# A change to a kernel

A Trainium2 kernel in raw Bass. Each change is traced through the code before it is run; then its result is given, and at the end why.

## The inputs

From the reference program:

~~~python
kernel_name = 'mk_vit_tower_cls_d1_tok_img1024_r4_543267'
~~~

The reference program's inputs, by name, type and shape:

~~~text
x: float32 [32, 3, 96, 96]
cls_tok: float32 [1, 1, 256]
L0_tok_cls_token: float32 [1, 1, 256]
L0_tok_cls_pos_embedding: float32 [1, 1, 256]
L0_tok_ln1_g: float32 [768]
L0_tok_ln1_b: float32 [768]
L0_tok_W: float32 [768, 256]
L0_tok_bias: float32 [256]
L0_tok_ln2_g: float32 [256]
L0_tok_ln2_b: float32 [256]
L0_attn_W: float32 [768, 256]
L0_attn_b: float32 [768]
L0_ffn_centroids: float32 [8, 256]
L0_ffn_ln_g: float32 [8, 256]
L0_ffn_ln_b: float32 [8, 256]
L0_ffn_w1: float32 [8, 1024, 256]
L0_ffn_b1: float32 [8, 1024]
L0_ffn_w2: float32 [8, 256, 1024]
L0_ffn_b2: float32 [8, 256]
~~~

## The kernel

This version passes the check below. Parts that the changes do not touch are left out, as marked.

~~~python
from contextlib import ExitStack
import numpy as np
import concourse.bass as bass
from concourse import mybir
F32 = mybir.dt.float32
F16 = mybir.dt.float16
I32 = mybir.dt.int32
ALU = mybir.AluOpType
ACT = mybir.ActivationFunctionType
AX = mybir.AxisListType
IMAGES, CHANNELS, SIDE, PATCH = 32, 3, 96, 16
GRID = SIDE // PATCH
PATCHES = GRID * GRID
PATCH_DIM = CHANNELS * PATCH * PATCH
D = 256
HEADS, HEAD_DIM = 16, 16
EXPERTS, HIDDEN = 8, 1024
EPS = 1e-5
TEMPERATURE = 10000.0
P = 128
T = PATCHES + 2
PER_TILE = 3
TT = PER_TILE * T
TP = PER_TILE * PATCHES
TILES = -(-IMAGES // PER_TILE)
LAST_IMAGES = IMAGES - (TILES - 1) * PER_TILE
TOKENS = IMAGES * T
KX = PATCH_DIM // P
KD = D // P
KF = HIDDEN // P
HC = P // HEAD_DIM
GROUPS = -(-HEADS // PER_TILE)
VW = HEAD_DIM + 1
MASKED = -1e30
SLOT_TILES = (TOKENS - EXPERTS) // P + EXPERTS
ROW = 2 * D + 8
NO_TOKEN = 4096.0
RING = 3
_WIDTHS = [("ident", P), ("before", P), ("iota", P), ("head_of_row", HC), ("head_in_stack", HEADS),
# ... lines 40 to 42 left out
COLS = {}
# ... lines 44 to 47 left out
TABLE = _at
def attention_tower(nc, x, tok_add, tok_add2, tok_gain, ln1_gb, tok_w, tok_bias, wqk, wv, bqk, bv,
                    centroids, expert_cols, expert_b2, w1, w2, table, out):
    rows_dram = nc.dram_tensor("token_rows", (TOKENS, ROW), F32)
    values_dram = nc.dram_tensor("value_rows", (TILES * TT, D), F32)
    with ExitStack() as ctx:
        def sb(name, shape, dt=F32):
            return ctx.enter_context(nc.sbuf_tensor(name, shape, dt))
        def sem(name):
            return ctx.enter_context(nc.semaphore(name))
# ... lines 58 to 63 left out
        aff_all = sb("aff_all", [P, TILES, EXPERTS])
        phase_a = ExitStack()
        def sa(name, shape, dt=F32):
            return phase_a.enter_context(nc.sbuf_tensor(name, shape, dt))
        tokw = sa("tokw", [P, KX, D])
        tok_row = sa("tok_row", [TT, D])
        gain = sa("gain", [TT, D])
        shift = sa("shift", [TT, D])
        ln1 = sa("ln1", [P, 2, KX])
        wqk_sb = sa("wqk_sb", [P, KD, 2 * D])
        wv_sb = sa("wv_sb", [P, KD, D])
        bqk_sb = sa("bqk_sb", [P, 4])
        bv_sb = sa("bv_sb", [TT, D])
        xin = sa("xin", [TP, 2, PATCH_DIM])
        xT = sa("xT", [P, KX, TT])
        z = sa("z", [TT, D])
        h = sa("h", [TT, D])
# ... lines 81 to 89 left out
        prob = sa("prob", [TT, HEADS, T])
        probT = sa("probT", [TT, GROUPS, PER_TILE * (TT + T)])
        h1 = sa("h1", [TT, D])
        shift2 = h1
# ... lines 94 to 113 left out
        through = sb("through", [P, EXPERTS, TILES])
# ... lines 115 to 141 left out
        ps = ctx.enter_context(nc.psum_tensor("ps", [P, 8, 512], F32))
        def c(name, n=P):
            a, w = COLS[name]
            return tab[0:n, a:a + w]
        ident = c("ident")
        def bank(n, width, parts=P, banks=1):
            return ps[0:parts, n:n + banks, :].rearrange("p b n -> p (b n)")[:, 0:width]
        p_xT = ps[:, 0:2, 0:3 * TP]
        p_z = bank(2, D, TT)
        p_hT = bank(3, KD * TT)
        p_v = ps[0:TT, 3, KD * TT:KD * TT + D]
        p_qk = bank(4, 4 * TT)
        p_o = bank(5, HEADS * VW, TT)
        p_aff = ps[0:TT, 4, 4 * TT:4 * TT + EXPERTS]
        p_xnT = ps[:, 5, HEADS * VW:HEADS * VW + KD * TT]
        p_s = ps[0:TT, 6:8, 0:HC * T]
        p_pT = [ps[0:TT, 6, 0:4 * TT], ps[0:TT, 7, 0:2 * TT]]
        p_count = bank(2, 2 * EXPERTS * TILES)
        p_slot = bank(4, SLOT_TILES)
        p_zT = bank(0, KD * P)
        p_hidT = bank(1, KF * P, P, 2)
        p_down = bank(7, D)
        s_table = sem("table_loaded")
        s_embed_w = sem("embedding_weights_loaded")
        s_rows = sem("token_rows_loaded")
        s_attn_w = sem("attention_weights_loaded")
        s_expert_c = sem("expert_consts_loaded")
        s_b2 = sem("expert_b2_loaded")
        s_w = sem("experts_loaded")
        s_set = sem("buffers_set")
        s_bq = sem("query_bias_scaled")
        s_shift = sem("shift_ready")
        s_x = [sem("x_loaded_even"), sem("x_loaded_odd")]
        s_xstat = sem("x_stats")
        s_xmv = sem("x_moments")
        s_xn = sem("x_normalised")
        s_xTp = sem("x_transposed")
        s_xT = sem("xT_ready")
        s_zp = sem("z_summed")
        s_z = sem("z_ready")
        s_zstat = sem("z_stats")
        s_zmv = sem("z_moments")
        s_zn = sem("z_normalised")
        s_zg = sem("z_scaled")
        s_h = sem("h_ready")
        s_hstat = sem("h_stats")
        s_hmv = sem("h_moments")
        s_hn = sem("h_normalised")
        s_hb = sem("h_plus_bv")
        s_hTp = sem("h_transposed")
        s_hT = sem("hT_ready")
        s_qkp = sem("qk_projected")
        s_q = sem("q_ready")
        s_k = sem("k_ready")
        s_kblk = sem("k_blocks_ready")
        s_vp = sem("v_projected")
        s_values = sem("values_kept")
        s_vput = sem("values_in_dram")
        s_vstack = sem("values_stacked")
        s_v = sem("v_blocks_ready")
        s_sp = sem("scores_summed")
        s_sm = sem("scores_masked")
        s_smax = sem("score_max")
        s_sub = sem("scores_shifted")
        s_exp = sem("exp_done")
        s_pTp = sem("probs_transposed")
        s_pT = sem("probT_ready")
        s_o = sem("attention_summed")
# ... lines 210 to 221 left out
        s_affp = sem("affinity_summed")
        s_aff = sem("affinity_kept")
        s_amax = sem("affinity_max")
        s_aexp = sem("alpha_exp")
# ... lines 226 to 231 left out
        SETS = 5 + 2 + PER_TILE
        LN_X, LN_Z, LN_H, LN_H1, LN_XN = range(5)
        def in_loop(t):
            return not isinstance(t, int)
        def above_zero(count):
            return in_loop(count) or count > 0
        def at(q, b, k):
            return q + (b + k) // 2, (b + k) % 2
        def exists(q, b, k=0):
            return in_loop(q) or 0 <= 2 * q + b + k < TILES
        def last(t):
            return not in_loop(t) and t == TILES - 1
        PAIRS = (1, (TILES - 3) // 2)
        SLOT_RINGS = (1, (SLOT_TILES - RING) // RING)
        r_dve = sem("routing_step")
        s_hot = sem("onehot_ready")
        s_count = sem("counts_summed")
        s_rowhot = sem("slot_hots_ready")
        s_slotp = sem("slots_summed")
        s_route = sem("gather_indices_ready")
        s_expert = sem("tile_experts_ready")
        s_gather = [sem(f"rows_gathered_{n}") for n in range(RING)]
        s_scatter = [sem(f"rows_scattered_{n}") for n in range(RING)]
        s_cur = sem("expert_columns_ready")
        s_zTp = sem("zn_transposed")
        s_zTe = sem("zT_ready")
        s_w1cur = sem("expert_w1_ready")
        s_b2cur = sem("expert_b2_ready")
        s_up = sem("up_summed")
        s_relu = sem("hidden_relu")
        s_down = sem("down_summed")
        s_y1 = sem("y_plus_b2")
        s_y = sem("y_ready")
        block = ctx.enter_context(nc.Block())
        @block.sync
        def _(sp):
            def load_x(q, b):
                t = 2 * q + b
                if above_zero(t - 1):
                    sp.wait_ge(s_xTp, t - 1)
                n = LAST_IMAGES * PATCHES if last(t) else TP
                sp.dma_start(xin[0:n, b, :], x[bass.ds(t * TP, n), :]).then_inc(s_x[b], 16)
            def stack_values(q, b):
                t = 2 * q + b
                tile_rows = values_dram[bass.ds(t * TT, TT), :]
                sp.wait_ge(s_values, t + 1)
                sp.dma_start(tile_rows, values[:, :]).then_inc(s_vput, 16)
                sp.wait_ge(s_vput, 16 * (t + 1))
                if above_zero(t):
                    sp.wait_ge(s_v, t)
                for r in range(PER_TILE):
                    sp.dma_start(vstack[r * T:(r + 1) * T, :, :],
                                 tile_rows.rearrange("(i k) d -> k i d", i=PER_TILE)).then_inc(s_vstack, 16)
            def store_rows(q, b):
                t = 2 * q + b
                sp.wait_ge(s_row, t + 1)
                sp.wait_ge(s_base, t + 1)
                sp.wait_ge(s_alpha, t + 1)
                n = LAST_IMAGES * T if last(t) else TT
                sp.dma_start(rows_dram[bass.ds(t * TT, n), :], rowbuf[0:n, b, :]).then_inc(s_stored[b], 16)
            def step(q, b):
                stack_values(q, b)
                if exists(q, b, 3):
                    load_x(*at(q, b, 3))
                if exists(q, b, -2):
                    store_rows(*at(q, b, -2))
            load_x(0, 0)
            sp.dma_start(tok_row[:, :], tok_bias.partition_broadcast(TT)).then_inc(s_rows, 16)
            sp.dma_start(gain[:, :], tok_gain).then_inc(s_rows, 16)
            sp.dma_start(shift[:, :], tok_add).then_inc(s_rows, 16)
            sp.dma_start(shift2[:, :], tok_add2).then_inc(s_rows, 16)
            load_x(0, 1)
            sp.dma_start(wqk_sb[:, :, :].rearrange("p c n -> p (c n)"), wqk).then_inc(s_attn_w, 16)
            sp.dma_start(bqk_sb[:, :], bqk).then_inc(s_attn_w, 16)
            sp.dma_start(wv_sb[:, :, :].rearrange("p c n -> p (c n)"), wv).then_inc(s_attn_w, 16)
            sp.dma_start(bv_sb[:, :], bv.partition_broadcast(TT)).then_inc(s_attn_w, 16)
            load_x(1, 0)
            sp.dma_start(cent_sb[:, :, :].rearrange("p c n -> p (c n)"), centroids).then_inc(s_expert_c, 16)
            sp.dma_start(cols_sb[:, :, :].rearrange("p e n -> p (e n)"), expert_cols).then_inc(s_expert_c, 16)
            step(0, 0)
            step(0, 1)
            step(1, 0)
            with sp.Fori(PAIRS[0], PAIRS[1] - 1) as j:
                step(j, 1)
                step(j + 1, 0)
            for t in range(2 * PAIRS[1] - 1, TILES):
                step(t // 2, t % 2)
            sp.wait_ge(s_zp, TILES)
            sp.wait_ge(s_zg, TILES)
            sp.dma_start(b2_sb[:, :, :].rearrange("p e n -> p (e n)"), expert_b2.partition_broadcast(P)).then_inc(s_b2, 16)
            for t in (TILES - 2, TILES - 1):
                store_rows(t // 2, t % 2)
        @block.gpsimd
        def _(pool):
            def inv_std(n, moments, t, parts=TT):
                pool.wait_ge(moments, t + 1)
                nc.gpsimd.tensor_tensor(var_eps[0:parts, n:n + 1], mv[0:parts, n, 1:2], eps_col[0:parts, :],
                                        ALU.add).then_inc(s_var[n], 1)
                pool.wait_ge(s_var[n], t + 1)
                nc.gpsimd.tensor_tensor(rstd[0:parts, n:n + 1], var_eps[0:parts, n:n + 1], half_col[0:parts, :],
                                        ALU.pow).then_inc(s_rstd[n], 1)
            def key_blocks(q, b, ch):
                t = 2 * q + b
                pool.wait_ge(s_k, t + 1)
                if above_zero(t):
                    pool.wait_ge(s_sp, t)
                for i in range(PER_TILE):
                    ins = nc.gpsimd.tensor_tensor(
                        kblk[:, ch, i, :, :],
                        kT[:, ch, i * T:(i + 1) * T].unsqueeze(1).to_broadcast([P, HC, T]),
                        c("head_of_row").unsqueeze(2).to_broadcast([P, HC, T]), ALU.mult)
                ins.then_inc(s_kblk, 1)
            def base(q, b):
                pool.wait_ge(s_x2, 2 * q + b + 1)
                if above_zero(q):
                    pool.wait_ge(s_stored[b], 16 * q)
                nc.gpsimd.tensor_tensor(rowbuf[:, b, D:2 * D], h1[:, :], xn[:, :], ALU.add).then_inc(s_base, 1)
            def value_bias(q, b):
                t = 2 * q + b
                pool.wait_ge(s_h, t + 1)
                if above_zero(t - 1):
                    pool.wait_ge(s_h1, t - 1)
                nc.gpsimd.tensor_tensor(hb[:, b, :], h[:, :], bv_sb[:, :], ALU.add).then_inc(s_hb, 1)
            def value_blocks(q, b):
                t = 2 * q + b
                pool.wait_ge(s_vstack, 16 * PER_TILE * (t + 1))
                if above_zero(t):
                    pool.wait_ge(s_o, t)
                nc.gpsimd.tensor_tensor(
                    vblk[:, :, :, 0:HEAD_DIM], vstack[:, :, :].rearrange("p i (a d) -> p i a d", a=HEADS),
                    c("head_in_stack", TT).unsqueeze(1).unsqueeze(3).to_broadcast([TT, PER_TILE, HEADS, HEAD_DIM]),
                    ALU.mult).then_inc(s_v, 1)
            nc.gpsimd.memset(eps_col[:], EPS).then_inc(s_set, 1)
            nc.gpsimd.memset(half_col[:], -0.5).then_inc(s_set, 1)
            nc.gpsimd.memset(xT[:], 0.0).then_inc(s_set, 1)
            nc.gpsimd.memset(qT[:], 0.0).then_inc(s_set, 1)
            nc.gpsimd.memset(probT[:], 0.0).then_inc(s_set, 1)
# ... lines 369 to 377 left out
            def step(q, b):
                t = 2 * q + b
                key_blocks(q, b, 0)
                if exists(q, b, 2):
                    inv_std(LN_X, s_xmv, t + 2, TP)
                if exists(q, b, 1):
                    inv_std(LN_H, s_hmv, t + 1)
                key_blocks(q, b, 1)
                if exists(q, b, 1):
                    value_bias(*at(q, b, 1))
                if exists(q, b, -1):
                    inv_std(LN_H1, s_h1mv, t - 1)
                value_blocks(q, b)
                if exists(q, b, -1):
                    inv_std(LN_XN, s_x2mv, t - 1)
                    base(*at(q, b, -1))
                if exists(q, b, 2):
                    inv_std(LN_Z, s_zmv, t + 2)
# ... lines 396 to 403 left out
            inv_std(LN_H1, s_h1mv, TILES - 1)
            inv_std(LN_XN, s_x2mv, TILES - 1)
            base((TILES - 1) // 2, (TILES - 1) % 2)
            pool.wait_ge(s_stored[0], 16 * -(-TILES // 2))
            pool.wait_ge(s_stored[1], 16 * (TILES // 2))
            def gather(t):
                if above_zero(t - RING + 1):
                    pool.wait_ge(s_y, t - RING + 1)
                nc.gpsimd.indirect_dma_start(
                    rows[:, t % RING, :], None, rows_dram[:, :],
                    bass.IndirectOffsetOnAxis(ap=gather_all[:, t:t + 1], axis=0)).then_inc(s_gather[t % RING], 16)
            pool.wait_ge(s_route, 1)
            for t in range(RING):
                gather(t)
            pool.wait_ge(s_expert, 1)
            for t in range(SLOT_TILES):
                if t + RING < SLOT_TILES:
                    gather(t + RING)
                pool.wait_ge(s_y, t + 1)
                nc.gpsimd.indirect_dma_start(
                    out, bass.IndirectOffsetOnAxis(ap=scatter_all[:, t:t + 1], axis=0), yout[:, t % RING, :], None,
                    bounds_check=TOKENS - 1, oob_is_err=False).then_inc(s_scatter[t % RING], 16)
            for u in range(RING):
                pool.wait_ge(s_scatter[u], 16 * len(range(u, SLOT_TILES, RING)))
        @block.scalar
        def _(act):
            act.dma_start(tab[:, :], table).then_inc(s_table, 16)
            act.dma_start(tokw[:, :, :].rearrange("p c n -> p (c n)"), tok_w).then_inc(s_embed_w, 16)
            act.dma_start(ln1[:, :, :].rearrange("p a c -> p (a c)"), ln1_gb).then_inc(s_embed_w, 16)
            def x_out(t):
                act.wait_ge(s_xTp, t + 1)
                if above_zero(t):
                    act.wait_ge(s_zp, t)
                for k in range(KX):
                    ins = nc.scalar.activation(
                        xT[:, k, :].rearrange("p (i k) -> p i k", i=PER_TILE)[:, :, 2:T],
                        p_xT[:, k // 3, (k % 3) * TP:(k % 3 + 1) * TP].rearrange("p (i k) -> p i k", i=PER_TILE),
                        ACT.Identity, bias=ln1[:, 1, k:k + 1], scale=ln1[:, 0, k:k + 1])
                ins.then_inc(s_xT, 1)
            def h_out(t):
                act.wait_ge(s_hTp, t + 1)
                if above_zero(t):
                    act.wait_ge(s_vp, t)
                ins = nc.scalar.activation(hT[:, :, :].rearrange("p c n -> p (c n)"), p_hT, ACT.Copy)
                ins.then_inc(s_hT, 1)
            def k_out(t):
                act.wait_ge(s_qkp, t + 1)
                if above_zero(t):
                    act.wait_ge(s_kblk, KD * t)
                for ch in range(KD):
                    ins = nc.scalar.activation(kT[:, ch, :], p_qk[:, (KD + ch) * TT:(KD + ch + 1) * TT],
                                               ACT.Identity, bias=bqk_sb[:, KD + ch:KD + ch + 1])
                ins.then_inc(s_k, 1)
            def q_out(t):
                if above_zero(t):
                    act.wait_ge(s_sp, t)
                blocks = qT[:, :, :].rearrange("p c (i s) -> p c i s", i=PER_TILE)[:, :, :, 0:T]
                for ch in range(KD):
                    ins = nc.scalar.activation(
                        blocks[:, ch], p_qk[:, ch * TT:(ch + 1) * TT].rearrange("p (i k) -> p i k", i=PER_TILE),
                        ACT.Identity, bias=bqk_sb[:, ch:ch + 1], scale=float(HEAD_DIM) ** -0.5)
                ins.then_inc(s_q, 1)
            def values_out(t):
                act.wait_ge(s_vp, t + 1)
                if above_zero(t):
                    act.wait_ge(s_vput, 16 * t)
                nc.scalar.activation(values[:, :], p_v, ACT.Copy).then_inc(s_values, 1)
            def load_expert(e):
                act.dma_start(w1_sb[:, bass.ds(e, 1), :, :].rearrange("p e c n -> p (e c n)"),
                              w1[bass.ds(e * P, P), :]).then_inc(s_w, 16)
                act.dma_start(w2_sb[:, bass.ds(e, 1), :, :].rearrange("p e c n -> p (e c n)"),
                              w2[bass.ds(e * P, P), :]).then_inc(s_w, 16)
            def exps(t):
                act.wait_ge(s_sub, t + 1)
                nc.scalar.activation(prob[:, :, :], prob[:, :, :], ACT.Exp).then_inc(s_exp, 1)
            def prob_out(t):
                act.wait_ge(s_pTp, t + 1)
                if above_zero(t):
                    act.wait_ge(s_o, t)
                blocks = probT[:, :, :].rearrange("p g (i s) -> p g i s", i=PER_TILE)[:, :, :, 0:T]
                nc.scalar.activation(blocks[:, 0:4], p_pT[0].rearrange("p (g i k) -> p g i k", g=4, i=PER_TILE), ACT.Copy)
                nc.scalar.activation(blocks[:, 4], p_pT[1][:, 0:TT].rearrange("p (i k) -> p i k", i=PER_TILE), ACT.Copy)
                nc.scalar.activation(blocks[0:T, 5], p_pT[1][0:T, TT:2 * TT].rearrange("p (i k) -> p i k", i=PER_TILE),
                                     ACT.Copy).then_inc(s_pT, 1)
            def xn_out(t):
                act.wait_ge(s_xnTp, t + 1)
                if above_zero(t):
                    act.wait_ge(s_affp, t)
                nc.scalar.activation(xnT[:, :, :].rearrange("p c n -> p (c n)"), p_xnT, ACT.Copy).then_inc(s_xnT, 1)
            def alpha_exp(t):
                act.wait_ge(s_amax, t + 1)
                nc.scalar.activation(aexp[:, :], amax[:, :], ACT.Exp, scale=-1.0).then_inc(s_aexp, 1)
            act.wait_ge(s_set, SETS)
            nc.scalar.activation(smax[:, 0:1], half_col[:, :], ACT.Exp)
            act.wait_ge(s_embed_w, 16 * 2)
            x_out(0)
            x_out(1)
            h_out(0)
            act.wait_ge(s_attn_w, 16 * 4)
            act.wait_ge(s_bq, 1)
            def step(q, b):
                t = 2 * q + b
                k_out(t)
                if exists(q, b, -1):
                    prob_out(t - 1)
                if exists(q, b, -2):
                    xn_out(t - 2)
                q_out(t)
                values_out(t)
                if exists(q, b, 2):
                    x_out(t + 2)
                if exists(q, b, -2):
                    alpha_exp(t - 2)
                if exists(q, b, 1):
                    h_out(t + 1)
                exps(t)
                if in_loop(t) or t < EXPERTS:
                    load_expert(t)
            step(0, 0)
            step(0, 1)
            step(1, 0)
            with act.Fori(PAIRS[0], PAIRS[1] - 1) as j:
                step(j, 1)
                step(j + 1, 0)
            for t in range(2 * PAIRS[1] - 1, TILES):
                step(t // 2, t % 2)
            xn_out(TILES - 2)
            prob_out(TILES - 1)
            alpha_exp(TILES - 2)
            xn_out(TILES - 1)
            alpha_exp(TILES - 1)
            def slot_step(j, u):
                t = RING * j + u
                act.wait_ge(s_up, KF * t + KF // 2)
                act.wait_ge(s_cur, t + 1)
                if above_zero(t - RING + 1):
                    act.wait_ge(s_down, t - RING + 1)
                for k in range(KF):
                    if k == KF // 2:
                        act.wait_ge(s_up, KF * (t + 1))
                    nc.scalar.activation(hidT[:, u, k, :], p_hidT[:, k * P:(k + 1) * P], ACT.Relu,
                                         bias=cur[:, u, 2 * KD + k:2 * KD + k + 1]).then_inc(s_relu, 1)
            for u in range(RING):
                slot_step(0, u)
            with act.Fori(*SLOT_RINGS) as j:
                for u in range(RING):
                    slot_step(j, u)
            for t in range(SLOT_RINGS[1] * RING, SLOT_TILES):
                slot_step(t // RING, t % RING)
        @block.tensor
        def _(pe):
            def x_turn(t, b):
                pe.wait_ge(s_xn, t + 1)
                if above_zero(t):
                    pe.wait_ge(s_xT, t)
                for k in range(KX):
                    ins = nc.tensor.transpose(p_xT[:, k // 3, (k % 3) * TP:(k % 3 + 1) * TP],
                                              xin[:, b, k * P:(k + 1) * P], ident[0:TP, 0:TP])
                ins.then_inc(s_xTp, 1)
            def embed(t):
                pe.wait_ge(s_xT, t + 1)
                if above_zero(t):
                    pe.wait_ge(s_z, t)
                for k in range(KX):
                    ins = nc.tensor.matmul(p_z, xT[:, k, :], tokw[:, k, :], start=k == 0, stop=k == KX - 1)
                ins.then_inc(s_zp, 1)
            def h_turn(t):
                pe.wait_ge(s_hn, t + 1)
                if above_zero(t):
                    pe.wait_ge(s_hT, t)
                    pe.wait_ge(s_values, t)
                for k in range(KD):
                    ins = nc.tensor.transpose(p_hT[:, k * TT:(k + 1) * TT], hn[:, k * P:(k + 1) * P], ident[0:TT, 0:TT])
                ins.then_inc(s_hTp, 1)
            def project_qk(t):
                pe.wait_ge(s_hT, t + 1)
                if above_zero(t):
                    pe.wait_ge(s_q, t)
                    pe.wait_ge(s_k, t)
                if above_zero(t - 2):
                    pe.wait_ge(s_aff, t - 2)
                for m in range(2 * KD):
                    for k in range(KD):
                        ins = nc.tensor.matmul(p_qk[:, m * TT:(m + 1) * TT], wqk_sb[:, k, m * P:(m + 1) * P],
                                               hT[:, k, :], start=k == 0, stop=k == KD - 1)
                ins.then_inc(s_qkp, 1)
            def project_v(t):
                for k in range(KD):
                    ins = nc.tensor.matmul(p_v, hT[:, k, :], wv_sb[:, k, :], start=k == 0, stop=k == KD - 1)
                ins.then_inc(s_vp, 1)
            def scores(t, ch):
                if ch == 0:
                    pe.wait_ge(s_q, t + 1)
                    if above_zero(t):
                        pe.wait_ge(s_pT, t)
                pe.wait_ge(s_kblk, KD * t + ch + 1)
                for i in range(PER_TILE):
                    ins = nc.tensor.matmul(p_s[:, ch, :], qT[:, ch, i * TT:(i + 1) * TT],
                                           kblk[:, ch, i, :, :].rearrange("p a k -> p (a k)"),
                                           start=i == 0, stop=i == PER_TILE - 1)
                if ch == KD - 1:
                    ins.then_inc(s_sp, 1)
            def prob_turn(t):
                pe.wait_ge(s_exp, t + 1)
                flat = prob[:, :, :].rearrange("p a k -> p (a k)")
                for g in range(GROUPS):
                    n = min(TT, HEADS * T - g * TT)
                    ins = nc.tensor.transpose(p_pT[g // 4][0:n, (g % 4) * TT:(g % 4 + 1) * TT],
                                              flat[:, g * TT:g * TT + n], ident[0:TT, 0:TT])
                ins.then_inc(s_pTp, 1)
            def attend(t, groups=range(GROUPS)):
                if groups[0] == 0:
                    pe.wait_ge(s_pT, t + 1)
                    pe.wait_ge(s_v, t + 1)
                    if above_zero(t):
                        pe.wait_ge(s_on, t)
                        pe.wait_ge(s_xnT, t)
                for g in groups:
                    heads = min(PER_TILE, HEADS - g * PER_TILE)
                    rows_g = heads * T
                    for i in range(PER_TILE):
                        ins = nc.tensor.matmul(
                            p_o[:, g * PER_TILE * VW:(g * PER_TILE + heads) * VW],
                            probT[0:rows_g, g, i * TT:(i + 1) * TT],
                            vblk[0:rows_g, i, g * PER_TILE:g * PER_TILE + heads, :].rearrange("p a v -> p (a v)"),
                            start=i == 0, stop=i == PER_TILE - 1)
                if g == GROUPS - 1:
                    ins.then_inc(s_o, 1)
            def xn_turn(t):
                pe.wait_ge(s_x2, t + 1)
                for k in range(KD):
                    ins = nc.tensor.transpose(p_xnT[:, k * TT:(k + 1) * TT], xn[:, k * P:(k + 1) * P], ident[0:TT, 0:TT])
                ins.then_inc(s_xnTp, 1)
            def affinity(t):
                pe.wait_ge(s_xnT, t + 1)
                for k in range(KD):
                    ins = nc.tensor.matmul(p_aff, xnT[:, k, :], cent_sb[:, k, :], start=k == 0, stop=k == KD - 1)
                ins.then_inc(s_affp, 1)
            pe.wait_ge(s_set, SETS)
            pe.wait_ge(s_table, 16)
            x_turn(0, 0)
            pe.wait_ge(s_embed_w, 16 * 2)
            embed(0)
            x_turn(1, 1)
            embed(1)
            h_turn(0)
            pe.wait_ge(s_attn_w, 16 * 4)
            pe.wait_ge(s_expert_c, 16 * 2)
            def step(q, b):
                t = 2 * q + b
                project_qk(t)
                if exists(q, b, -2):
                    xn_turn(t - 2)
                if exists(q, b, -1):
                    prob_turn(t - 1)
                project_v(t)
                if exists(q, b, -1):
                    attend(t - 1, range(GROUPS // 2))
                scores(t, 0)
                if exists(q, b, -2):
                    affinity(t - 2)
                if exists(q, b, 2):
                    x_turn(t + 2, b)
                if exists(q, b, -1):
                    attend(t - 1, range(GROUPS // 2, GROUPS))
                scores(t, 1)
                if exists(q, b, 1):
                    h_turn(t + 1)
                if exists(q, b, 2):
                    embed(t + 2)
            step(0, 0)
            step(0, 1)
            step(1, 0)
            with pe.Fori(*PAIRS) as j:
                step(j, 1)
                step(j + 1, 0)
            for t in range(2 * PAIRS[1] + 1, TILES):
                step(t // 2, t % 2)
            xn_turn(TILES - 2)
            prob_turn(TILES - 1)
            affinity(TILES - 2)
            attend(TILES - 1)
            xn_turn(TILES - 1)
            pe.wait_ge(s_aff, TILES - 1)
            affinity(TILES - 1)
            ET = EXPERTS * TILES
            hot = onehot[0:TT, :, :].rearrange("p e t -> p (e t)")
            pe.wait_ge(s_hot, 1)
            nc.tensor.matmul(p_count[0:TT, 0:ET], c("before", TT)[:, 0:TT], hot, start=True, stop=True)
            nc.tensor.matmul(p_count[:, ET:2 * ET], ones[0:TT, :], hot, start=True, stop=True).then_inc(s_count, 1)
            for t in range(TILES):
                pe.wait_ge(s_rowhot, t + 1)
                ins = nc.tensor.matmul(p_slot, row_hot[0:TT, t, :], tile_token[0:TT, t, :],
                                       start=t == 0, stop=t == TILES - 1)
            ins.then_inc(s_slotp, 1)
            def zn_turn(j, u):
                t = RING * j + u
                pe.wait_ge(s_gather[u], 16 * (j + 1))
                if above_zero(t):
                    pe.wait_ge(s_zTe, t)
                for k in range(KD):
                    ins = nc.tensor.transpose(p_zT[:, k * P:(k + 1) * P], rows[:, u, k * P:(k + 1) * P], ident)
                ins.then_inc(s_zTp, 1)
            def up(t, u):
                pe.wait_ge(s_zTe, t + 1)
                pe.wait_ge(s_w1cur, t + 1)
                for m in range(KF):
                    if m % (KF // 2) == 0 and above_zero(KF * t):
                        pe.wait_ge(s_relu, KF * (t - 1) + m + KF // 2)
                    for k in range(KD):
                        ins = nc.tensor.matmul(p_hidT[:, m * P:(m + 1) * P], w1_cur[:, u, k, m * P:(m + 1) * P],
                                               zT[:, u, k, :], start=k == 0, stop=k == KD - 1)
                    ins.then_inc(s_up, 1)
            def down(t, u, e, ks):
                for k in ks:
                    if k == 0 and above_zero(t):
                        pe.wait_ge(s_y1, t)
                    pe.wait_ge(s_relu, KF * t + k + 1)
                    ins = nc.tensor.matmul(p_down, hidT[:, u, k, :],
                                           w2_sb[:, bass.ds(e, 1), k, :].rearrange("p e n -> p (e n)"),
                                           start=k == 0, stop=k == KF - 1)
                if k == KF - 1:
                    ins.then_inc(s_down, 1)
# ... lines 727 to 731 left out
            def slot_step(j, u):
                t = RING * j + u
                e = pe.value_load(expert[0:1, bass.ds(t, 1)], min_val=0, max_val=EXPERTS - 1)
                if in_loop(t) or t + 1 < SLOT_TILES:
                    up(t + 1, (u + 1) % RING)
                down(t, u, e, range(KF // 2))
                if in_loop(t) or t + 2 < SLOT_TILES:
                    zn_turn(j + (u + 2) // RING, (u + 2) % RING)
                down(t, u, e, range(KF // 2, KF))
# ... lines 741 to 748 left out
        def _(dve):
            def moments(n, s_stat, s_mv, t, pieces, parts=TT):
                for i, piece in enumerate(pieces):
                    ins = nc.vector.bn_stats(stats[0:parts, n, i, :], piece)
                ins.then_inc(s_stat, 1)
                dve.wait_ge(s_stat, t + 1)
                dve.sem_inc(s_passed_dve, 1)
                nc.vector.bn_aggr(mv[0:parts, n, :],
                                  stats[0:parts, n, 0:len(pieces), :].rearrange("p a s -> p (a s)")).then_inc(s_mv, 1)
            def normalise(to, source, n, t, parts=TT):
                dve.wait_ge(s_rstd[n], t + 1)
                return nc.vector.tensor_scalar(to, source, mv[0:parts, n, 0:1], rstd[0:parts, n:n + 1],
                                               ALU.subtract, ALU.mult)
            def x_moments(q, b):
                dve.wait_ge(s_x[b], 16 * (q + 1))
                half = PATCH_DIM // 2
                moments(LN_X, s_xstat, s_xmv, 2 * q + b, [xin[:, b, 0:half], xin[:, b, half:PATCH_DIM]], TP)
            def x_norm(t, b):
                normalise(xin[:, b, :], xin[:, b, :], LN_X, t, TP).then_inc(s_xn, 1)
            def z_moments(t):
                dve.wait_ge(s_zp, t + 1)
                nc.vector.tensor_tensor(z[:, :], p_z, tok_row[:, :], ALU.add).then_inc(s_z, 1)
                dve.wait_ge(s_z, t + 1)
                moments(LN_Z, s_zstat, s_zmv, t, [z[:, :]])
            def h_moments(t):
                normalise(z[:, :], z[:, :], LN_Z, t).then_inc(s_zn, 1)
                dve.wait_ge(s_zn, t + 1)
                nc.vector.tensor_tensor(z[:, :], z[:, :], gain[:, :], ALU.mult).then_inc(s_zg, 1)
                dve.wait_ge(s_zg, t + 1)
                if above_zero(t):
                    dve.wait_ge(s_hb, t)
                nc.vector.tensor_tensor(h[:, :], z[:, :], shift[:, :], ALU.add).then_inc(s_h, 1)
                dve.wait_ge(s_h, t + 1)
                moments(LN_H, s_hstat, s_hmv, t, [h[:, :]])
            def h_norm(t):
                if above_zero(t):
                    dve.wait_ge(s_hTp, t)
                normalise(hn[:, :], h[:, :], LN_H, t).then_inc(s_hn, 1)
            def softmax_in(t):
                dve.wait_ge(s_sp, t + 1)
                if above_zero(t):
                    dve.wait_ge(s_pTp, t)
                nc.vector.tensor_tensor(
                    prob[:, :, :].rearrange("p (c a) k -> p c a k", c=KD), p_s.rearrange("p c (a k) -> p c a k", a=HC),
                    c("causal", TT).unsqueeze(1).unsqueeze(1).to_broadcast([TT, KD, HC, T]), ALU.add).then_inc(s_sm, 1)
                dve.wait_ge(s_sm, t + 1)
                nc.vector.tensor_reduce(smax[:, :], prob[:, :, :], AX.X, ALU.max).then_inc(s_smax, 1)
                dve.wait_ge(s_smax, t + 1)
                nc.vector.tensor_tensor(prob[:, :, :], prob[:, :, :],
                                        smax[:, :].unsqueeze(2).to_broadcast([TT, HEADS, T]),
                                        ALU.subtract).then_inc(s_sub, 1)
            def h1_moments(t, b):
                dve.wait_ge(s_o, t + 1)
                o = p_o.rearrange("p (a v) -> p a v", a=HEADS)
                nc.vector.reciprocal(srec[:, :], o[:, :, HEAD_DIM]).then_inc(s_rec, 1)
                dve.wait_ge(s_rec, t + 1)
                if above_zero(t):
                    dve.wait_ge(s_base, t)
                nc.vector.tensor_tensor(h1[:, :].rearrange("p (a d) -> p a d", a=HEADS), o[:, :, 0:HEAD_DIM],
                                        srec[:, :].unsqueeze(2).to_broadcast([TT, HEADS, HEAD_DIM]),
                                        ALU.mult).then_inc(s_on, 1)
                dve.wait_ge(s_on, t + 1)
                dve.wait_ge(s_hb, t + 1)
                nc.vector.tensor_tensor(h1[:, :], h1[:, :], hb[:, b, :], ALU.add).then_inc(s_h1, 1)
                dve.wait_ge(s_h1, t + 1)
                moments(LN_H1, s_h1stat, s_h1mv, t, [h1[:, :]])
            def xn_moments(t):
                if above_zero(t):
                    dve.wait_ge(s_xnTp, t)
                if above_zero(t):
                    dve.wait_ge(s_base, t)
                normalise(xn[:, :], h1[:, :], LN_H1, t).then_inc(s_x2, 1)
                dve.wait_ge(s_x2, t + 1)
                moments(LN_XN, s_x2stat, s_x2mv, t, [xn[:, :]])
            def zn_row(q, b):
                if above_zero(q):
                    dve.wait_ge(s_stored[b], 16 * q)
                normalise(rowbuf[:, b, 0:D], xn[:, :], LN_XN, 2 * q + b).then_inc(s_row, 1)
            def keep_affinity(t):
                dve.wait_ge(s_affp, t + 1)
                nc.vector.tensor_reduce(amax[:, :], p_aff, AX.X, ALU.max).then_inc(s_amax, 1)
                nc.vector.tensor_copy(aff_all[0:TT, bass.ds(t, 1), :].rearrange("p t e -> p (t e)"), p_aff)\
                    .then_inc(s_aff, 1)
            def alpha(t, b):
                dve.wait_ge(s_aexp, t + 1)
                nc.vector.tensor_scalar(ainc[:, :], aexp[:, :], 1.0, None, ALU.add).then_inc(s_ainc, 1)
                dve.wait_ge(s_ainc, t + 1)
                nc.vector.reciprocal(rowbuf[:, b, 2 * D:2 * D + 1], ainc[:, :]).then_inc(s_alpha, 1)
# ... lines 837 to 839 left out
            for i in range(PER_TILE):
                nc.vector.tensor_copy(vblk[:, i, :, HEAD_DIM], c("head_in_stack", TT)).then_inc(s_set, 1)
            dve.wait_ge(s_set, SETS)
            x_moments(0, 0)
            x_norm(0, 0)
            x_moments(0, 1)
            x_norm(1, 1)
            dve.wait_ge(s_rows, 16 * 4)
            nc.vector.tensor_tensor(shift[:, :], shift[:, :], shift2[:, :], ALU.add).then_inc(s_shift, 1)
            dve.wait_ge(s_attn_w, 16 * 4)
            nc.vector.tensor_scalar(bqk_sb[:, 0:KD], bqk_sb[:, 0:KD], float(HEAD_DIM) ** -0.5, None, ALU.mult)\
                .then_inc(s_bq, 1)
            dve.wait_ge(s_shift, 1)
            z_moments(0)
            h_moments(0)
            h_norm(0)
            z_moments(1)
            dve.wait_ge(s_expert_c, 16 * 2)
            def step(q, b):
                t = 2 * q + b
                if exists(q, b, 2):
                    x_moments(*at(q, b, 2))
                if exists(q, b, 1):
                    h_moments(t + 1)
                if exists(q, b, 2):
                    x_norm(t + 2, b)
                if exists(q, b, 1):
                    h_norm(t + 1)
                if exists(q, b, -2):
                    keep_affinity(t - 2)
                if exists(q, b, -1):
                    h1_moments(t - 1, 1 - b)
                softmax_in(t)
                if exists(q, b, -1):
                    xn_moments(t - 1)
                if exists(q, b, -2):
                    alpha(t - 2, b)
                if exists(q, b, 2):
                    z_moments(t + 2)
                if exists(q, b, -1):
                    zn_row(*at(q, b, -1))
            step(0, 0)
            step(0, 1)
            step(1, 0)
            with dve.Fori(*PAIRS) as j:
                step(j, 1)
                step(j + 1, 0)
            for t in range(2 * PAIRS[1] + 1, TILES):
                step(t // 2, t % 2)
            end = TILES - 1
            keep_affinity(end - 1)
            alpha(end - 1, 1 - end % 2)
            h1_moments(end, end % 2)
            xn_moments(end)
            zn_row(end // 2, end % 2)
            keep_affinity(end)
            alpha(end, end % 2)
            steps = [0]
            def beside(ins):
                steps[0] += 1
                ins.then_inc(r_dve, 1)
            def then(ins):
                beside(ins)
                dve.wait_ge(r_dve, steps[0])
            def wide(ap, shape, *axes):
                for a in axes:
                    ap = ap.unsqueeze(a)
                return ap.to_broadcast(shape)
            ET = EXPERTS * TILES
            aff = aff_all[0:TT, :, :]
            te = [TT, TILES, EXPERTS]
            et = [TT, EXPERTS, TILES]
            then(nc.vector.tensor_reduce(r_max[0:TT, :], aff, AX.X, ALU.max))
            then(nc.vector.tensor_tensor(r_val[0:TT], aff, wide(r_max[0:TT, :], te, 2), ALU.is_ge))
            then(nc.vector.tensor_tensor(r_val[0:TT], r_val[0:TT], wide(c("rank", TT), te, 1), ALU.mult))
            then(nc.vector.tensor_reduce(r_first[0:TT, :], r_val[0:TT], AX.X, ALU.max))
            then(nc.vector.tensor_tensor(r_val[0:TT], r_val[0:TT], wide(r_first[0:TT, :], te, 2), ALU.is_equal))
            nc.vector.tensor_tensor(onehot[0:TT].rearrange("p e t -> p t e"), r_val[0:TT],
                                    wide(c("live", TT), te, 2), ALU.mult).then_inc(s_hot, 1)
            dve.wait_ge(s_count, 1)
            then(nc.vector.tensor_copy(tot[:, :, :].rearrange("p e t -> p (e t)"), p_count[:, ET:2 * ET]))
            then(nc.vector.tensor_tensor_scan(through[:, :, :].rearrange("p e t -> p (e t)"), c("restart"),
                                              tot[:, :, :].rearrange("p e t -> p (e t)"), 0.0, ALU.mult, ALU.add))
            shape = [P, EXPERTS, TOKENS // P + 1]
            beside(nc.vector.tensor_tensor(r_cmp[:, :, :], through[:, :, TILES - 1].unsqueeze(2).to_broadcast(shape),
                                           wide(c("gt_slots"), shape, 1), ALU.is_gt))
            then(nc.vector.tensor_tensor(place[0:TT], through[0:TT], tot[0:TT], ALU.subtract))
            beside(nc.vector.tensor_reduce(n_tiles[:, :], r_cmp[:, :, :], AX.X, ALU.add))
            then(nc.vector.tensor_tensor(place[0:TT], place[0:TT],
                                         p_count[0:TT, 0:ET].rearrange("p (e t) -> p e t", e=EXPERTS), ALU.add))
            then(nc.vector.tensor_tensor_scan(tile_end[:, :], ones[:, 0:EXPERTS], n_tiles[:, :], 0.0,
                                              ALU.mult, ALU.add))
            then(nc.vector.tensor_tensor(tile_start[:, :], tile_end[:, :], n_tiles[:, :], ALU.subtract))
            then(nc.vector.scalar_tensor_tensor(place[0:TT], wide(tile_start[0:TT, :], et, 2), float(P), place[0:TT],
                                                ALU.mult, ALU.add))
            then(nc.vector.tensor_tensor(place[0:TT], place[0:TT], onehot[0:TT], ALU.mult))
            then(nc.vector.tensor_reduce(pos[0:TT, :], place[0:TT].rearrange("p e t -> p t e"), AX.X, ALU.add))
            shape = [TT, TILES, SLOT_TILES - 1]
            then(nc.vector.tensor_tensor(r_ge[0:TT], wide(pos[0:TT, :], shape, 2), wide(c("ge_slots", TT), shape, 1),
                                         ALU.is_ge))
            then(nc.vector.tensor_reduce(slot_tile[0:TT, :], r_ge[0:TT], AX.X, ALU.add))
            beside(nc.vector.scalar_tensor_tensor(slot_row[0:TT, :], slot_tile[0:TT, :], -float(P), pos[0:TT, :],
                                                  ALU.mult, ALU.add))
            shape = [TT, TILES, SLOT_TILES]
            then(nc.vector.tensor_tensor(tile_hot[0:TT], wide(slot_tile[0:TT, :], shape, 2),
                                         wide(c("tile_no", TT), shape, 1), ALU.is_equal))
            beside(nc.vector.tensor_tensor(tile_token[0:TT], tile_hot[0:TT], wide(c("token", TT), shape, 2), ALU.mult))
            for t in range(TILES):
                nc.vector.tensor_scalar(row_hot[0:TT, t, :], c("iota", TT), slot_row[0:TT, t:t + 1], None,
                                              ALU.is_equal).then_inc(s_rowhot, 1)
# ... lines 950 to 971 left out
            def z_out(t, u):
                dve.wait_ge(s_zTp, t + 1)
                dve.wait_ge(s_cur, t + 1)
                if above_zero(t - RING + 1):
                    dve.wait_ge(s_up, KF * (t - RING + 1))
                for k in range(KD):
                    ins = nc.vector.tensor_scalar(zT[:, u, k, :], p_zT[:, k * P:(k + 1) * P], cur[:, u, k:k + 1],
                                                  cur[:, u, KD + k:KD + k + 1], ALU.mult, ALU.add)
                ins.then_inc(s_zTe, 1)
# ... lines 981 to 1000 left out
            def slot_step(j, u):
                t = RING * j + u
                if in_loop(t) or t + 2 < SLOT_TILES:
                    z_out(t + 2, (u + 2) % RING)
                finish(j, u)
                if in_loop(t) or t + RING < SLOT_TILES:
                    columns(j + 1, u)
# ... lines 1008 to 1014 left out
def _table():
    t = np.zeros((P, TABLE), np.float32)
    p = np.arange(P)[:, None]
    def put(name, value):
        a, w = COLS[name]
        t[:, a:a + w] = value
# ... lines 1021 to 1033 left out
    put("restart", np.tile(np.arange(TILES) > 0, EXPERTS))
    return t
def _positions():
    ys, xs = np.meshgrid(np.arange(GRID), np.arange(GRID), indexing="ij")
    omega = np.arange(D // 4, dtype=np.float32) / np.float32(D // 4 - 1)
    omega = (np.float32(1.0) / np.float32(TEMPERATURE) ** omega).astype(np.float32)
    ys = ys.reshape(-1)[:, None].astype(np.float32) * omega
    xs = xs.reshape(-1)[:, None].astype(np.float32) * omega
    return np.concatenate([np.sin(xs), np.cos(xs), np.sin(ys), np.cos(ys)], axis=1).astype(np.float32)
def _chunks(a):
    return np.ascontiguousarray(a.reshape(-1, P, a.shape[-1]).transpose(1, 0, 2).reshape(P, -1))
def kernel(x, cls_tok, L0_tok_cls_token, L0_tok_cls_pos_embedding, L0_tok_ln1_g, L0_tok_ln1_b, L0_tok_W,
# ... lines 1046 to 1051 left out
    def row(a):
        return np.asarray(a).reshape(1, -1)
    def image_rows(first, second, patch):
        patch = np.broadcast_to(patch, (PATCHES, D))
        return np.tile(np.concatenate([first, second, patch]), (PER_TILE, 1))
# ... lines 1057 to 1063 left out
    inputs = {
# ... lines 1065 to 1067 left out
        "tok_gain": image_rows(none, none, row(L0_tok_ln2_g)),
        "ln1_gb": np.concatenate([np.asarray(L0_tok_ln1_g), np.asarray(L0_tok_ln1_b)]).reshape(2 * KX, P).T,
        "tok_w": _chunks(np.asarray(L0_tok_W)),
        "tok_bias": np.asarray(L0_tok_bias).reshape(D),
# ... lines 1072 to 1084 left out
    for name, a in inputs.items():
        a = np.ascontiguousarray(a)
        arrays[f"in_{name}"] = a
        aps[name] = nc.dram_tensor(f"in_{name}", a.shape, mybir.dt.from_np(a.dtype), kind="ExternalInput").ap()
    out = nc.dram_tensor("out", (TOKENS, D), F32, kind="ExternalOutput").ap()
# ... lines 1090 to 1093 left out
~~~

## The check

Each version is built for the chip and then run in the instruction-level simulator with its race detector on. The run must end, and the outputs must be finite and agree with the reference within bounds. A version can fail by a data race, a semaphore race, a deadlock, NaN or inf, wrong values, a read of memory that it has not written, or a refusal by the build. The simulator fills memory that was never written with NaN and refuses most reads of bytes that still belong to an earlier tile.

## Change 1, to the kernel above

~~~diff
--- before.py
+++ after.py
@@ -175,8 +175,8 @@
         s_xstat = sem("x_stats")
         s_xmv = sem("x_moments")
         s_xn = sem("x_normalised")
-        s_xTp = sem("x_transposed")
-        s_xT = sem("xT_ready")
+        s_xTp = sem("x_halves_transposed")
+        s_xT = sem("xT_chunks_ready")
         s_zp = sem("z_summed")
         s_z = sem("z_ready")
         s_zstat = sem("z_stats")
@@ -268,7 +268,7 @@
             def load_x(q, b):
                 t = 2 * q + b
                 if above_zero(t - 1):
-                    sp.wait_ge(s_xTp, t - 1)
+                    sp.wait_ge(s_xTp, 2 * (t - 1))
                 n = LAST_IMAGES * PATCHES if last(t) else TP
                 sp.dma_start(xin[0:n, b, :], x[bass.ds(t * TP, n), :]).then_inc(s_x[b], 16)
             def stack_values(q, b):
@@ -335,7 +335,7 @@
                 pool.wait_ge(s_k, t + 1)
                 if above_zero(t):
                     pool.wait_ge(s_sp, t)
-                for i in range(PER_TILE):
+                for i in range(LAST_IMAGES if last(t) else PER_TILE):
                     ins = nc.gpsimd.tensor_tensor(
                         kblk[:, ch, i, :, :],
                         kT[:, ch, i * T:(i + 1) * T].unsqueeze(1).to_broadcast([P, HC, T]),
@@ -431,15 +431,15 @@
             act.dma_start(tokw[:, :, :].rearrange("p c n -> p (c n)"), tok_w).then_inc(s_embed_w, 16)
             act.dma_start(ln1[:, :, :].rearrange("p a c -> p (a c)"), ln1_gb).then_inc(s_embed_w, 16)
             def x_out(t):
-                act.wait_ge(s_xTp, t + 1)
                 if above_zero(t):
                     act.wait_ge(s_zp, t)
                 for k in range(KX):
-                    ins = nc.scalar.activation(
+                    if k % 3 == 0:
+                        act.wait_ge(s_xTp, 2 * t + k // 3 + 1)
+                    nc.scalar.activation(
                         xT[:, k, :].rearrange("p (i k) -> p i k", i=PER_TILE)[:, :, 2:T],
                         p_xT[:, k // 3, (k % 3) * TP:(k % 3 + 1) * TP].rearrange("p (i k) -> p i k", i=PER_TILE),
-                        ACT.Identity, bias=ln1[:, 1, k:k + 1], scale=ln1[:, 0, k:k + 1])
-                ins.then_inc(s_xT, 1)
+                        ACT.Identity, bias=ln1[:, 1, k:k + 1], scale=ln1[:, 0, k:k + 1]).then_inc(s_xT, 1)
             def h_out(t):
                 act.wait_ge(s_hTp, t + 1)
                 if above_zero(t):
@@ -504,10 +504,10 @@
             def step(q, b):
                 t = 2 * q + b
                 k_out(t)
+                if exists(q, b, -2):
+                    xn_out(t - 2)
                 if exists(q, b, -1):
                     prob_out(t - 1)
-                if exists(q, b, -2):
-                    xn_out(t - 2)
                 q_out(t)
                 values_out(t)
                 if exists(q, b, 2):
@@ -555,16 +555,17 @@
             def x_turn(t, b):
                 pe.wait_ge(s_xn, t + 1)
                 if above_zero(t):
-                    pe.wait_ge(s_xT, t)
+                    pe.wait_ge(s_xT, KX * t)
                 for k in range(KX):
                     ins = nc.tensor.transpose(p_xT[:, k // 3, (k % 3) * TP:(k % 3 + 1) * TP],
                                               xin[:, b, k * P:(k + 1) * P], ident[0:TP, 0:TP])
-                ins.then_inc(s_xTp, 1)
+                    if k % 3 == 2:
+                        ins.then_inc(s_xTp, 1)
             def embed(t):
-                pe.wait_ge(s_xT, t + 1)
                 if above_zero(t):
                     pe.wait_ge(s_z, t)
                 for k in range(KX):
+                    pe.wait_ge(s_xT, KX * t + k + 1)
                     ins = nc.tensor.matmul(p_z, xT[:, k, :], tokw[:, k, :], start=k == 0, stop=k == KX - 1)
                 ins.then_inc(s_zp, 1)
             def h_turn(t):
@@ -597,10 +598,11 @@
                     if above_zero(t):
                         pe.wait_ge(s_pT, t)
                 pe.wait_ge(s_kblk, KD * t + ch + 1)
-                for i in range(PER_TILE):
+                images = LAST_IMAGES if last(t) else PER_TILE
+                for i in range(images):
                     ins = nc.tensor.matmul(p_s[:, ch, :], qT[:, ch, i * TT:(i + 1) * TT],
                                            kblk[:, ch, i, :, :].rearrange("p a k -> p (a k)"),
-                                           start=i == 0, stop=i == PER_TILE - 1)
+                                           start=i == 0, stop=i == images - 1)
                 if ch == KD - 1:
                     ins.then_inc(s_sp, 1)
             def prob_turn(t):
@@ -664,9 +666,13 @@
                     affinity(t - 2)
                 if exists(q, b, 2):
                     x_turn(t + 2, b)
-                if exists(q, b, -1):
+                if last(t):
+                    scores(t, 1)
                     attend(t - 1, range(GROUPS // 2, GROUPS))
-                scores(t, 1)
+                else:
+                    if exists(q, b, -1):
+                        attend(t - 1, range(GROUPS // 2, GROUPS))
+                    scores(t, 1)
                 if exists(q, b, 1):
                     h_turn(t + 1)
                 if exists(q, b, 2):
@@ -867,9 +873,12 @@
                     h_norm(t + 1)
                 if exists(q, b, -2):
                     keep_affinity(t - 2)
+                if last(t):
+                    softmax_in(t)
                 if exists(q, b, -1):
                     h1_moments(t - 1, 1 - b)
-                softmax_in(t)
+                if not last(t):
+                    softmax_in(t)
                 if exists(q, b, -1):
                     xn_moments(t - 1)
                 if exists(q, b, -2):
@@ -893,7 +902,6 @@
             xn_moments(end)
             zn_row(end // 2, end % 2)
             keep_affinity(end)
-            alpha(end, end % 2)
             steps = [0]
             def beside(ins):
                 steps[0] += 1
@@ -909,6 +917,7 @@
             aff = aff_all[0:TT, :, :]
             te = [TT, TILES, EXPERTS]
             et = [TT, EXPERTS, TILES]
+            dve.wait_ge(s_aff, TILES)
             then(nc.vector.tensor_reduce(r_max[0:TT, :], aff, AX.X, ALU.max))
             then(nc.vector.tensor_tensor(r_val[0:TT], aff, wide(r_max[0:TT, :], te, 2), ALU.is_ge))
             then(nc.vector.tensor_tensor(r_val[0:TT], r_val[0:TT], wide(c("rank", TT), te, 1), ALU.mult))
@@ -916,6 +925,7 @@
             then(nc.vector.tensor_tensor(r_val[0:TT], r_val[0:TT], wide(r_first[0:TT, :], te, 2), ALU.is_equal))
             nc.vector.tensor_tensor(onehot[0:TT].rearrange("p e t -> p t e"), r_val[0:TT],
                                     wide(c("live", TT), te, 2), ALU.mult).then_inc(s_hot, 1)
+            alpha(end, end % 2)
             dve.wait_ge(s_count, 1)
             then(nc.vector.tensor_copy(tot[:, :, :].rearrange("p e t -> p (e t)"), p_count[:, ET:2 * ET]))
             then(nc.vector.tensor_tensor_scan(through[:, :, :].rearrange("p e t -> p (e t)"), c("restart"),
~~~

### Trace

1. The diff, hunk by hunk.
- `s_xTp` and `s_xT` are renamed and change unit: halves and chunks.
- `load_x` waits `2 * (t - 1)` on `s_xTp`; buffer `xin`.
- `key_blocks` writes fewer images of `kblk` on the last tile.
- `x_out` waits per half and increments `s_xT` per chunk; `p_xT` banks 0 and 1, `xT`.
- The scalar `step` swaps `xn_out` and `prob_out`; banks 5, 6 and 7.
- `x_turn` increments `s_xTp` twice; `embed` waits per chunk; bank 2.
- `scores` uses fewer images on the last tile; banks 6 and 7.
- The tensor `step` puts `scores(t, 1)` before the second half of `attend` when `last(t)`.
- The vector `step` puts `softmax_in` before `h1_moments` when `last(t)`.
- `alpha(end, ...)` moves behind the `s_hot` increment, and `dve.wait_ge(s_aff, TILES)` is added.

2. Constants. TILES = 11, LAST_IMAGES = 2, T = 38, TT = 114, TP = 108, KX = 6, KD = 2, GROUPS = 6. `PAIRS` = (1, 4), so tensor and vector loops cover t = 3..8, and t = 9, 10 are unrolled. `last(t)` is true only for the integer 10.

3. Count of `s_xTp`. `if k % 3 == 2: ins.then_inc(s_xTp, 1)` fires at k = 2 and 5. After tile t the total is 2t + 2.
- `x_out(0)` waits for 1 at k = 0 and 2 at k = 3. `x_out(5)` waits for 11 and 12. `x_out(10)` waits for 21 and 22, and the final total is 22.
- `load_x` for t = 2 waits for 2, so tile 0 is fully transposed and `xin[:, 0]` is free. For t = 10 it waits for 18, which is tiles 0 to 8, and tile 8 was the last in slot 0. The old meaning is kept.

4. Does the first half's read share a bank with running transposes? Chunks 0 to 2 go to bank 0 (324 columns) and chunks 3 to 5 to bank 1. The scalar engine reads bank 0 after 2t + 1, when only bank 1 remains to be written. Matmul-class instructions complete in program order, so the increment at k = 2 covers k = 0 and 1. The next `x_turn` waits `s_xT >= KX * t`, that is 6, 30 and 60 for t = 1, 5 and 10: every chunk of tile t - 1 is out of both banks.

5. Count of `s_xT`. Six per tile from one strictly FIFO engine. `embed(0)` waits for 1..6, `embed(5)` for 31..36, `embed(10)` for 61..66, total 66. Overwriting `xT` still needs `act.wait_ge(s_zp, t)`, standing before the k loop, and `s_zp` comes from the last matmul of `embed(t - 1)`. Can the split waits disturb the accumulation in bank 2? Between the six matmuls the tensor queue holds only waits, and the vector engine reads bank 2 after `s_zp`. The group stays whole, and `pe.wait_ge(s_z, t)` precedes its first matmul.

6. Start-up cycle? The tensor queue has `x_turn(0, 0)`, `embed(0)`, `x_turn(1, 1)`, `embed(1)`. `x_out(0)` needs only `s_xTp`. `x_out(1)` needs `s_zp >= 1`, given by `embed(0)`, and `s_xTp` 3 and 4 from `x_turn(1, 1)`. There is no cycle.

7. Scalar swap. The tensor step issues `xn_turn(t - 2)` before `prob_turn(t - 1)`, so the new order follows the producer. At t = 5, `xn_out(3)` waits `s_xnTp >= 4` and `s_affp >= 3`; the latter is `affinity(2)`, in tensor step 4. `xn_turn(3)` waits `s_x2 >= 4`, from vector step 4. Neither needs `prob_out(4)`. Bank 5 is read while the tensor engine may write 6 and 7. `attend(4)` into bank 5 waits `s_xnT >= 4`, which `xn_out(3)` gives. At t = 2, `xn_out(0)` waits `s_xnTp >= 1`, from tensor step 2. The order closes without a cycle.

8. Fewer images on tile 10. `qT` blocks sit at stride TT + T while `scores` slices at i * TT, so block i lands on output rows i * 38 onward and the rest is zero from `memset(qT[:], 0.0)`. With i = 0, 1 the matmuls still write all 114 rows; rows 76 to 113 become 0, not unwritten. `stop=i == images - 1` matches. `kblk` image 2 is neither written nor read on tile 10; even a third written block would be harmless. The softmax of zero rows plus the mask stays finite. `store_rows` keeps 2 * 38 = 76 rows, and the routing multiplies by `c("live", TT)`; `_table` is partly left out, but those rows were padding before too. The pool increment on the last `ins` still counts once per ch, giving 22 in all.

9. Tensor reorder at t = 10. `scores(10, 1)` waits `s_kblk >= 22`. `key_blocks(10, 1)` follows `key_blocks(10, 0)` in the pool queue, needing `s_k >= 11` and `s_sp >= 10`, and comes before `inv_std(LN_H1, s_h1mv, 9)`. It does not depend on `attend(9)`. The delayed `attend` half goes to bank 5, and `s_o` = 10 is still given by g = 5. `vblk` is overwritten only after `s_o >= 10`, and so is `probT` in `prob_out(10)`. Bank 7 is free for scores because `s_pT >= 10` was waited at ch 0.

10. Vector reorder at t = 10. `softmax_in(10)` waits `s_sp >= 11` and `s_pTp >= 10`. `prob_turn(9)` is early in tensor step 10. Does anything before `scores(10, 1)` need `h1_moments(9)`? `attend(9, first)` waits `s_on >= 9` and `s_xnT >= 9`, both about tile 8; `scores(10, 0)` needs `prob_out(9)`, which needs `s_o >= 9`; `xn_turn(8)` needs `s_x2 >= 9`, from step 9. None needs it. Afterwards `h1_moments(9)` waits `s_o >= 10`, unblocked by the second `attend`. While the vector engine reads banks 6 and 7, the tensor engine writes 5. `prob_turn(10)` waits `s_exp >= 11`, after that read. `xn_turn(9)` waits `s_x2 >= 10`, after the read of `p_o`.

11. Does `affinity(9)` overwrite bank 4 under `keep_affinity(8)`? It needs `s_exp >= 11`, from `softmax_in(10)`, still behind `keep_affinity(8)` on the FIFO vector queue. Safe in the new order.

12. Moved `alpha`. The removed block carried waits on `s_aexp` 11 and `s_ainc` 11. The second used to ensure that the last `aff_all` copy had completed; the Trainium skill's page "VectorE: DVE Perf Modes" says the DRAIN does not make a same-engine read-after-write safe. `dve.wait_ge(s_aff, TILES)` sits before the first `tensor_reduce` of `aff`, and `s_aff` reaches exactly 11. That closes the read.

13. Are the moved accesses safe? `aexp` for tile 10 is written after `s_amax >= 11`, itself behind `alpha(9)`, so its reader is done. `amax` has no later writer in print. `rowbuf[:, 0, 2D]` is free since `zn_row(10)` waited `s_stored[0] >= 80`. `store_rows(10)` still waits `s_alpha >= 11`; `alpha(10)` waits only for the scalar engine and itself. `onehot` is read again after `s_count`, which follows `s_hot`. `r_dve` counting is untouched. Could `r_val` or `onehot` share bytes with `aexp` or `ainc`? Their allocations are left out, so this stays open and no printed line shows it.

14. Weighing. Counts match for both changed semaphores, and the tile 10 reorders have no cycle. The riskiest new access is the routing read of `aff_all` once `alpha` is gone, closed by `dve.wait_ge(s_aff, TILES)`. The bank 0 read under bank 1 transposes is closed by the per-half wait. The remaining doubt is the hidden placement of the small buffers. The forecast is a pass.

Verdict before the run: it passes the check (chance of passing: 89 in 100).

### Result

The version passed the check.

## Why change 1 passed

A near version failed with a data race:

~~~text
RaceCondition: Single-core race (core 0)
READ(aff_all) without proper synchronization with prior op WRITE(aff_all) which is DVE instruction #324, but this READ is only synchronized with DVE instructions through #321.
Prior Instruction I-3669 : DVE TensorCopy out=[dt.float32@aff_all_set+80:[[88, 114], [1, 8]]] in=[dt.float32@ps_set+2504:[[4096, 114], [1, 8]]]  update:S[affinity_kept]++1
Current Instruction I-3670 : DVE TensorReduce out=[dt.float32@r_max_set:[[11, 114], [1, 11]]] in=[dt.float32@aff_all_set:[[88, 114], [8, 11], [1, 8]]] op=AluOpType.max axis=AxisListType.X  update:S[routing_step]++1
~~~

From that version to this one:

~~~diff
--- before.py
+++ after.py
@@ -918,4 +918,5 @@
             te = [TT, TILES, EXPERTS]
             et = [TT, EXPERTS, TILES]
+            dve.wait_ge(s_aff, TILES)
             then(nc.vector.tensor_reduce(r_max[0:TT, :], aff, AX.X, ALU.max))
             then(nc.vector.tensor_tensor(r_val[0:TT], aff, wide(r_max[0:TT, :], te, 2), ALU.is_ge))
~~~

The place most easily broken is the routing's first read of `aff_all`. `keep_affinity(end)` ends with a `tensor_copy` into `aff_all`, and the first routing `tensor_reduce` on the same Vector queue reads all eleven tiles.

In the passing kernel `alpha(end, end % 2)` stood between them. Its `dve.wait_ge(s_ainc, t + 1)` waits on an instruction issued after the copy, and so also covered the copy. This change moves `alpha` behind the `s_hot` increment. `dve.wait_ge(s_aff, TILES)` replaces that cover: the copy adds 1 to `s_aff` per tile, so 11 is reached only when the last copy has completed.

The near version lacks exactly this line. Its message names the pair: I-3669, `TensorCopy` with `update:S[affinity_kept]++1`, is DVE #324, while the `TensorReduce` I-3670 is synchronized only through #321.

The deciding rule is that Vector program order does not make a same-engine read-after-write safe. It comes from the Trainium skill's page "VectorE: DVE Perf Modes", and the message agrees. That page measured a following `tensor_copy` seeing the tail of the writer's output stale. This exact pair on a chip was not run.

The trace in hindsight. Step 12 decided it: it lists the waits that left with `alpha`, sees that the `s_ainc` wait had covered the copy, and closes the read with `dve.wait_ge(s_aff, TILES)`. The near version's message confirms this.



Step 13 left open whether `r_val` or `onehot` shares bytes with `aexp` or `ainc`. Their allocations are not printed; the simulator pass settles it for the checker only. Step 8 takes the stride TT + T of `qT` with the allocation left out. `i * TT` in `scores` and the printed width of `probT` make it likely, and the correct values support it.

To carry over. When a block between a Vector write and a Vector read of the same buffer is moved away, list the waits that go with it. Check that a cover still precedes the read, such as a wait on the writer's own increment, or on that of a later compute instruction in the queue, or an explicit drain.
